# A change to a kernel

A Trainium2 kernel in raw Bass. Each change is traced through the code before it is run; then its result is given, and at the end why.

## The inputs

The reference program's inputs, by name, type and shape:

~~~text
x: float32 [1, 2048, 256]
ctx_1024: float32 [1, 1601, 256]
mask_1x1xSxS2_ik0: int32 [1, 1, 2048, 1601]
L0_attn_Wq: float32 [256, 256]
L0_attn_Wk: float32 [256, 256]
L0_attn_Wv: float32 [256, 256]
L0_attn_q_gamma: float32 [16]
L0_attn_q_beta: float32 [16]
L0_attn_k_gamma: float32 [16]
L0_attn_k_beta: float32 [16]
L0_attn_Wo: float32 [256, 256]
L0_attn_bo: float32 [256]
L0_xattn_Wq: float32 [256, 256]
L0_xattn_bq: float32 [256]
L0_xattn_Wk: float32 [256, 256]
L0_xattn_bk: float32 [256]
L0_xattn_Wv: float32 [256, 256]
L0_xattn_bv: float32 [256]
L0_xattn_Wo: float32 [256, 256]
L0_xattn_bo: float32 [256]
L0_ffn_weight: float32 [256, 256]
L0_ffn_bias: float32 [256]
L1_attn_w_attn: float32 [768, 256]
L1_attn_b_attn: float32 [768]
L1_attn_w_proj: float32 [256, 256]
L1_attn_b_proj: float32 [256]
L1_attn_w_fc: float32 [1024, 256]
L1_attn_b_fc: float32 [1024]
L1_attn_w_mlp_proj: float32 [256, 1024]
L1_attn_b_mlp_proj: float32 [256]
L1_xattn_q_w: float32 [256, 256]
L1_xattn_q_b: float32 [256]
L1_xattn_k_w: float32 [256, 256]
L1_xattn_k_b: float32 [256]
L1_xattn_v_w: float32 [256, 256]
L1_xattn_v_b: float32 [256]
L1_xattn_o_w: float32 [256, 256]
L1_xattn_o_b: float32 [256]
L1_ffn_gate_w: float32 [8, 256]
L1_ffn_gate_bias: float32 [8]
L1_ffn_w1: float32 [8, 512, 256]
L1_ffn_w2: float32 [8, 256, 512]
L1_ffn_w3: float32 [8, 512, 256]
L1_ffn_sw1: float32 [512, 256]
L1_ffn_sw2: float32 [256, 512]
L1_ffn_sw3: float32 [512, 256]
~~~

## The kernel

This version passes the check below. Parts that the changes do not touch are left out, as marked.

~~~python
from contextlib import ExitStack, contextmanager
import numpy as np
import concourse.bass as bass
from concourse import mybir
F32 = mybir.dt.float32
BF16 = mybir.dt.bfloat16
F16 = mybir.dt.float16
F32R = mybir.dt.float32r
I32 = mybir.dt.int32
I16 = mybir.dt.int16
FP8 = mybir.dt.float8e4
ALU = mybir.AluOpType
# ... lines 13 to 16 left out
S = 2048
# ... lines 18 to 64 left out
def attention_phase(nc, e, keys, causal, masked, loads, query, key, value, ahead, projection, normed, eps, kept=None,
# ... lines 66 to 76 left out
    wide = not causal and not masked
# ... lines 78 to 98 left out
    lead = (0.46 if masks_ahead else 0.36 if causal else 0.28 if not masked else 0.21) * sum(width)
# ... lines 100 to 105 left out
    before = {n: share[ring[i - 1]] if i else 0 for i, n in enumerate(ring)}
    early_units = share[ns - 1]
    with ExitStack() as held, phase(nc) as sem:
# ... lines 109 to 116 left out
        s_ready, exp_done, pv_done = sem("s_ready"), sem("exp_done"), sem("pv_done")
# ... lines 118 to 185 left out
        with nc.Block() as block:
# ... lines 187 to 230 left out
                    sp.dma_start(e.rd[8 * c:8 * c + 8].rearrange("h (a n) -> (h a) n", n=P), sums[c]).then_inc(rec_out, 16)
                def load_inverse(c):
                    sp.wait_ge(rec_out, 16 * (c + 1))
                    sp.wait_ge(s_ready, (14 + c) * ns)
                    for a in range(0, S, HALF):
                        src = e.rd[8 * c:8 * c + 8, a:a + HALF].unsqueeze(0).broadcast_to([HD, 8, HALF])
                        sp.dma_start(rec[c][:, a:a + HALF], src).then_inc(rec_in[c], 16)
                for dst, src in loads:
                    sp.dma_start(dst, src).then_inc(loaded, 16)
                for dst, src in ahead:
                    sp.dma_start(dst, src).then_inc(ahead_in, 16)
                if reach_of is not None:
                    for c in range(NC):
                        sp.dma_start(stacks[1 + c].bitcast(F32)[:, 0:S2], reach_of[c * P:(c + 1) * P, :]).then_inc(reach_in, 16)
                set_units(0)
                for i in range(0, len(work), 2):
                    store(sp, i)
                    if i == n_first + 2:
                        stored_until(sp, n_first)
                        load(0)
                stored_until(sp, len(work))
                if reach_of is not None:
                    sp.wait_ge(reaches, NC)
                for b in (1, 2):
                    set_units(b)
                load(1)
                for c in range(NC):
                    sp.dma_start(w_out[:, c, :], projection[c * P:(c + 1) * P].rearrange("(h d) o -> d h o", d=HD)).then_inc(o_weights_in, 16)
                place_max(0)
                for h in range(H):
                    if h + 2 < H:
                        load(h + 2)
                    if h:
                        keep_out(h - 1)
                    if h == 14:
                        load_inverse(0)
                    if h + 1 < H:
                        place_max(h + 1)
                    if h >= 2:
                        for dst, src in later[2 * h - 4:2 * h - 2]:
                            sp.dma_start(dst, src).then_inc(later_in, 16)
                    if h == 9:
                        load_sums(0)
                    elif h == 11:
                        store_inverse(0)
                load_sums(1)
                store_inverse(1)
                load_inverse(1)
                for half in range(2):
                    place_last(sp, half, (0, 1))
                if later:
                    sp.wait_ge(later_in, 16 * len(later))
                sp.wait_ge(ahead_in, 16 * len(ahead))
                sp.wait_ge(pv_done, H * nk)
                if masks_ahead:
                    sp.wait_ge(mask_chain, 4 * NT + 8 * NT2)
                first = 0 if scale_next is None else 4
                for dst, src in prefetch[:first]:
                    sp.dma_start(dst, src).then_inc(weights_in, 16)
                for dst, src in prefetch[first:]:
                    sp.dma_start(dst, src).then_inc(fetched, 16)
                if first:
                    sp.wait_ge(weights_in, 16 * first)
                if prefetch:
                    sp.wait_ge(fetched, 16 * len(prefetch[first:]))
            @block.gpsimd
            def _(pool):
                for i in range(1, len(work), 2):
                    store(pool, i)
                if reach_of is not None:
                    pool.wait_ge(reaches, NC)
                    nc.gpsimd.partition_all_reduce(e.reach, e.reach, P, RMAX).then_inc(reaches, 1)
                pool.wait_ge(ahead_in, 16 * len(ahead))
                if v_bias:
                    if loads:
                        pool.wait_ge(loaded, 16 * len(loads))
                    shift = e.bv_row.rearrange("p (h d) -> p h d", h=H)
                    for t, (a, n) in enumerate(k_tiles):
                        pool.wait_ge(v_kept, t + 1)
                        nc.gpsimd.tensor_tensor(e.values[0:n, t, :, 0:HD], e.values[0:n, t, :, 0:HD],
                                                shift[0:n], ALU.add).then_inc(v_shifted, 1)
                def add_bias(t):
                    nc.gpsimd.tensor_tensor(residual[:, t, :], e.x_nat[:, t, :], e.b_row, ALU.add).then_inc(biased, 1)
                if not select:
                    pool.wait_ge(exp_done, 1)
                    for t in range(NT):
                        add_bias(t)
                if masks_ahead:
                    pool.wait_ge(front_made, len(front))
                    chain = Chain(pool, mask_chain)
                    pieces = []
                    for t in range(NT):
                        wide = tiles(S2, -(-S2 // 4))
                        pieces += [("mask", t, P, wide[0:2]), ("mask", t, P, wide[2:4])]
                        if t < NT2:
                            wide = tiles(S, CH)
                            pieces += [("maskT", t, min(P, S2 - t * P), wide[0:2]), ("maskT", t, min(P, S2 - t * P), wide[2:4])]
                    stages = [e.mask_stage[:, i * HALF:(i + 1) * HALF] for i in range(2)]
                    read_by = []
                    def fetch(i):
                        name, t, rows, cut = pieces[i]
                        start, end = cut[0][0], cut[-1][0] + cut[-1][1]
                        if i >= 2:
                            pool.wait_ge(mask_chain, read_by[i - 2])
                        nc.gpsimd.dma_start(stages[i % 2].bitcast(I32)[0:rows, 0:end - start],
                                            e.d[name][t * P:t * P + rows, start:end]).then_inc(mask_in[i % 2], 16)
                    fetch(0)
                    for i, (name, t, rows, cut) in enumerate(pieces):
                        if i + 1 < len(pieces):
                            fetch(i + 1)
                        pool.wait_ge(mask_in[i % 2], 16 * (i // 2 + 1))
                        for a, n in cut:
                            stage = stages[i % 2][0:rows, a - cut[0][0]:a - cut[0][0] + n]
                            if name == "mask":
                                chain.link(nc.gpsimd.tensor_scalar(e.mask_add[:, t, a:a + n], stage.bitcast(I32), 0.0, MASKED,
                                                                   ALU.is_equal, ALU.mult))
                            else:
                                chain.link(nc.gpsimd.tensor_scalar(stage, stage.bitcast(I32), 0.0, None, ALU.is_equal))
                                chain.link(nc.gpsimd.tensor_copy(e.mask_one[0:rows, t, a:a + n], stage, saturate=False))
                        read_by.append(chain.n)
                if select:
                    for h in range(H):
                        for n, (kt, rows, half, first, diagonal, last) in enumerate(slots):
                            if diagonal:
                                pool.wait_ge(exp_done, h * ns + n + 1)
                                crossed = e.prob[(h * nk + kt) % P_SLOTS][:, kt * P:(kt + 1) * P]
                                nc.gpsimd.affine_select(crossed, crossed, [[1, P]], ALU.is_ge, 0.0, base=0,
                                                        channel_multiplier=-1).then_inc(selected, 1)
                        for t in range(2 * h, min(2 * h + 2, NT)):
                            add_bias(t)
                if scale_next is not None:
                    pool.wait_ge(weights_in, 16 * 4)
                    scale_weights(nc, e, scale_next)
            @block.scalar
            def _(act):
                def copy_out(h):
                    act.wait_ge(pv_done, (h + 1) * nk)
                    if h >= 2:
                        act.wait_ge(o_out[h % 2], 80 * (h // 2))
                    nc.scalar.activation(e.osb[h % 2], O_PS, ACT.Copy).then_inc(o_copied, 1)
                def cut_high(i):
                    (w, bias, src), dst, o, a, n = work[i]
                    act.wait_ge(front_made, place["cut", i] + 1)
                    if i >= SLOTS:
                        act.wait_ge(stored[i % SLOTS], 16 * (i // SLOTS))
                    nc.scalar.activation(parts[:, i % SLOTS, 0, 0:n], front_bank(("cut", i))[:, 0:n], ACT.Identity,
                                         bias=0.0 if bias is None else bias[:, o:o + 1]).then_inc(high, 1)
                if loads:
                    act.wait_ge(loaded, 16 * len(loads))
                for kind, i in front:
                    if kind == "cut":
                        cut_high(i)
                    else:
                        n = k_tiles[i][1]
                        act.wait_ge(front_made, place[kind, i] + 1)
                        source = front_bank((kind, i))[0:n, 0:D].rearrange("p (h d) -> p h d", h=H)
                        nc.scalar.activation(e.values[0:n, i, :, 0:HD], source, ACT.Copy).then_inc(v_kept, 1)
                for h in range(H):
                    for n, (kt, rows, half, first, diagonal, last) in enumerate(slots):
                        g = h * ns + n
                        tile = h * nk + kt
                        act.wait_ge(s_ready, g + 1)
                        if tile >= P_SLOTS:
                            act.wait_ge(pv_done, tile - P_SLOTS + 1)
                        nc.scalar.activation(e.prob[tile % P_SLOTS][0:rows, half * HALF + first:(half + 1) * HALF],
                                             S_PS(g)[0:rows, first:HALF], ACT.Exp,
                                             scale=e.exp_scale[0:rows, layer:layer + 1]).then_inc(exp_done, 1)
                        if n == 0 and h:
                            copy_out(h - 1)
                copy_out(H - 1)
                nc.scalar.activation(e.std, e.eps5.broadcast_to([P, NT]), ACT.Sqrt).then_inc(rooted, 1)
                act.wait_ge(rooted, 1)
                for half in range(2):
                    place_last(act, half, (2, 3))
                for g in range(NT // 4):
                    four = slice(4 * g, 4 * g + 4)
                    act.wait_ge(measured, g + 1)
                    nc.scalar.activation(e.std[:, four], e.mv[:, four, 1], ACT.Sqrt, bias=eps).then_inc(rooted, 1)
                    if kept is not None and g < OPENED // 2:
                        for t in range(4 * g, 4 * g + 4, 2):
                            both = e.ps[:, PAIR_BANKS[t // 2], :].rearrange("p (t c) -> p t c", t=2)
                            nc.scalar.activation(kept[:, t:t + 2, :], both, ACT.Copy)
                    act.wait_ge(centre, 2 * g + 2)
                    for t in range(4 * g, 4 * g + (4 if g < 3 else 2)):
                        nc.scalar.activation(normed[:, t, :], total(t), ACT.Identity, scale=e.rstd[:, t:t + 1],
                                             bias=shift[:, t:t + 1]).then_inc(normed_sem, 1)
                    if g:
                        act.wait_ge(turned_back, 2 * g - 1)
                        nc.scalar.activation(e.xT[:, 0, (g - 1) * CH:g * CH], e.ps[:, PAIR_BANKS[2 * g - 2], :], ACT.Copy)
                act.wait_ge(turned_back, 2 * g + 1)
                nc.scalar.activation(e.xT[:, 0, g * CH:(g + 1) * CH], e.ps[:, PAIR_BANKS[2 * g], :], ACT.Copy)
            @block.tensor
            def _(pe):
                def bank_free(f):
                    if f >= FRONT:
                        held_by, which = front[f - FRONT]
                        pe.wait_ge(low if held_by == "cut" else v_kept, which + 1)
                def made(kind, i):
                    bank_free(place[kind, i])
                    bank = front_bank((kind, i))
                    (w, bias, src), dst, o, a, n = work[i]
                    if w is None:
                        for t in range(n // P):
                            at, place_of = bank[:, t * P:(t + 1) * P], a // P + t
                            rows = slice(place_of * 2 * D + src * D + o * P, place_of * 2 * D + src * D + (o + 1) * P)
                            nc.tensor.matmul(at, e.rot_own[:, rows], e.ident, start=True, stop=False)
                            last = nc.tensor.matmul(at, e.rot_added[:, 2 * place_of + src, :], e.ident, start=False, stop=True)
                    else:
                        for c in range(NC):
                            last = nc.tensor.matmul(bank[:, 0:n], w[:, c, o * P:(o + 1) * P],
                                                    src[:, c, a:a + n], start=(c == 0), stop=(c == NC - 1))
                    last.then_inc(front_made, 1)
                def value_part(t, c):
                    (a, n), bank = k_tiles[t], front_bank(("value", t))
                    if c == 0:
                        bank_free(place["value", t])
                    part = nc.tensor.matmul(bank[0:n, 0:D], v_source[:, c, a:a + n], v_weights[:, c, :],
                                            start=(c == 0), stop=(c == NC - 1))
                    if c == NC - 1:
                        part.then_inc(front_made, 1)
                def unit(h, u):
                    t, piece, a, w, diagonal, count = units[u]
                    g, b = h * nu + u, h % 3
                    if u == 0:
                        pe.wait_ge(stack_in[b], 192 * (h // 3 + 1))
                    if g >= M_BANKS:
                        pe.wait_ge(unit_used, g - M_BANKS + 1)
                    bank, first = e.ps[:, g % M_BANKS, :], g % 2 * ROWS
                    rows = slice(first, first + KQ)
                    for i in range(count):
                        for j in range(4):
                            at = (t + i) * P + 32 * j
                            last = nc.tensor.matmul(bank[quarter(j), i * w:i * w + w], qs[b][rows, at:at + 32],
                                                    ks[b][rows, a:a + w], start=True, stop=True)
                    last.then_inc(unit_ready, 1)
                def scores(h, n):
                    kt, rows, half, first, diagonal, _ = slots[n]
                    diagonal = diagonal and not select
                    g, b = h * ns + n, h % 3
                    if n == 0:
                        pe.wait_ge(max_in, 32 * (h + 1))
                    if g >= 2:
                        pe.wait_ge(exp_done, g - 1)
                    groups = -(-rows // 32)
                    for bank in range(2):
                        lo, hi = max(first, bank * CH), (bank + 1) * CH
                        if lo >= hi:
                            continue
                        crossed = diagonal and lo == first
                        at = bank * ROWS
                        for j in range(groups):
                            last = nc.tensor.matmul(S_PS(g)[quarter(j), lo:hi], ks[b][at:at + KM, kt * P + 32 * j:kt * P + 32 * j + 32],
                                                    qs[b][at:at + KM, half * HALF + lo:half * HALF + hi],
                                                    start=True, stop=not (crossed or masked))
# ... lines 485 to 489 left out
                    if not masked:
# ... lines 491 to 501 left out
                def product(h, n):
                    kt, rows, _, _, _, _ = slots[n]
                    tile = h * nk + kt
                    pe.wait_ge(exp_done, h * ns + n + 1)
# ... lines 506 to 511 left out
                    weights = e.prob[tile % P_SLOTS].rearrange("p (b j q) -> p b j q", j=4, q=P)
# ... lines 513 to 561 left out
                for n in range(2):
                    scores(0, n)
                    if masked:
                        mask_scores(0, n)
                for h in range(H):
                    for n in range(ns):
# ... lines 568 to 576 left out
                        if masked and h * ns + n + 2 < H * ns:
# ... lines 578 to 590 left out
                pe.wait_ge(exp_done, H * ns)
# ... lines 592 to 608 left out
            def _(dve):
# ... lines 610 to 620 left out
                def unit(h, u):
# ... lines 622 to 632 left out
                    elif masked:
# ... lines 634 to 781 left out
def rope_phase(nc, e, more, arena_end, product_names, bias_names):
# ... lines 783 to 786 left out
    with phase(nc) as sem, nc.sbuf_tensor(f"turning_{nc.next_id()}", [P, 4 * ROW + 4 * P], F32) as turning:
# ... lines 788 to 798 left out
        later += [(wide[:, i * P:(i + 1) * P], e.d[n]) for i, n in enumerate(("masked", "upper"))]
# ... lines 800 to 1739 left out
def build(nc, dram, out):
    e = Env()
    e.d, e.out = dram, out
    with ExitStack() as ctx, ExitStack() as early:
# ... lines 1744 to 1756 left out
        e.xT = halves(sb("xT", NC * S))
# ... lines 1758 to 1793 left out
        e.prob = [m[:, i * S:(i + 1) * S] for m in flat for i in range(2)]
# ... lines 1795 to 1891 left out
        def cross(names, masked, layer, later=(), prefetch=()):
            wo, bo = names[6:]
            attention_phase(nc, e, S2, False, masked, [],
# ... lines 1895 to 1932 left out
def constants():
# ... lines 1934 to 1939 left out
    return {
        "ident": np.eye(P, dtype=f), "masked": f(MASKED) * np.eye(P, dtype=f),
# ... lines 1942 to 1974 left out
~~~

## The check

Each version is built for the chip and then run in the instruction-level simulator with its race detector on. The run must end, and the outputs must be finite and agree with the reference within bounds. A version can fail by a data race, a semaphore race, a deadlock, NaN or inf, wrong values, a read of memory that it has not written, or a refusal by the build. The simulator fills memory that was never written with NaN and refuses most reads of bytes that still belong to an earlier tile. The race detector takes semaphore waits and drains, with what follows from them, as order. Queue order serves between TensorE's matmuls and transposes, except in the row-tile case below; on another engine it does not order a compute instruction's write after an earlier compute instruction's read, whatever the distance. It also counts as data races, when nothing orders them, two engines on one PSUM bank and 32-partition quadrant, reads included; two matmuls from different row tiles of one tiling mode into one bank and quadrant; and two Pool instructions in which different Q7 cores both read or both write the same 16 partitions, the cores being counted from each operand's start partition. A wait on an engine's compute instruction covers its earlier compute instructions. Most reads of SBUF or PSUM bytes last written under another tensor's name are refused, padding included.

## Change 1, to the kernel above

~~~diff
--- before.py
+++ after.py
@@ -311,6 +311,9 @@
                                                 shift[0:n], ALU.add).then_inc(v_shifted, 1)
                 def add_bias(t):
                     nc.gpsimd.tensor_tensor(residual[:, t, :], e.x_nat[:, t, :], e.b_row, ALU.add).then_inc(biased, 1)
+                if masked:
+                    pool.wait_ge(exp_done, 1)
+                    nc.gpsimd.tensor_scalar(e.prob[0][:, 0:64], e.prob[0][:, 0:64], 2.0, None, ALU.min)
                 if not select:
                     pool.wait_ge(exp_done, 1)
                     for t in range(NT):
~~~

### Trace

1. The diff has one hunk, in the Pool block of `attention_phase`, after `add_bias` is defined and before `if not select:`. Under `if masked:` it adds `pool.wait_ge(exp_done, 1)` and an in-place `tensor_scalar` with `ALU.min` 2.0 on `e.prob[0][:, 0:64]`. It touches SBUF buffer `prob[0]`, columns 0 to 63 of all 128 partitions, and waits on `exp_done`. It increments no semaphore. No PSUM bank, shape or tag changes.

2. Does the branch run? `masked` is a parameter of `attention_phase`, and `cross(names, masked, layer, ...)` passes one through. The code carries masked paths: `mask_scores(0, n)`, `elif masked:`, `start=True, stop=not (crossed or masked)`, and a Pool chain that builds `mask_add` ahead. The cross calls themselves are left out, but those paths indicate at least one masked phase.

3. Who writes the bytes first? ScalarE writes `e.prob[tile % P_SLOTS][0:rows, half * HALF + first:(half + 1) * HALF]` and increments `exp_done`. For h=0, n=0, g=0 it first waits `s_ready >= 1`. If slot 0 is kt=0, half=0, first=0, then tile=0 and the write covers columns 0 to HALF-1 of `prob[0]`, including 0:64, with `exp_done` becoming 1. The slot list is left out, so that layout is the natural one and not a shown fact. Under it, the new wait orders the Pool read and write after this exp, so the first-write question closes.

4. Is the instruction legal? GpSimd cannot touch PSUM, but `e.prob` is a slice of `flat` buffers that GpSimd already accesses in `affine_select(crossed, crossed, ...)`. A `tensor_scalar` with a `None` second scalar appears in the mask chain: `tensor_scalar(stage, stage.bitcast(I32), 0.0, None, ALU.is_equal)`. Input and output start on the same partition, so each Q7 core keeps its own 16. No refusal is visible.

5. Do the values change? The exponentials follow subtraction of a row maximum, placed by `place_max`, so entries should be about 1 or less. A minimum with 2.0 then leaves them as they are. The arithmetic is harmless, which leaves only the ordering.

6. Who reads `prob[0]` next? TensorE, in `product`: `pe.wait_ge(exp_done, h * ns + n + 1)`. It then uses `weights = e.prob[tile % P_SLOTS].rearrange("p (b j q) -> p b j q", j=4, q=P)`, which views all of `prob[0]`. Pool and PE are both released by `exp_done`. Does PE wait for the Pool write? The new instruction has no `then_inc`, so no semaphore names its completion directly.

7. Could a later Pool increment cover it? A wait on an engine's compute instruction covers its earlier compute instructions, so the candidates are increments after the new line. `biased` comes from `add_bias`, `mask_chain` from the mask chain when `masks_ahead`, and `selected` from the `select` branch. `v_shifted` is incremented before the new line, so a wait on it covers nothing new. Lines 506 to 511 of `product` are left out. The natural waits there are on the values (`v_kept` or `v_shifted`) and on `selected`. `selected` arises only under `select`, which handles the causal diagonal, while `cross` passes causal as `False`. `biased` concerns `residual`, which the score product does not read. No printed line gives PE a wait past the new Pool write.

8. Do the later trips close it? For tile = P_SLOTS, ScalarE overwrites `prob[0]` after `act.wait_ge(pv_done, tile - P_SLOTS + 1)`, that is `pv_done >= 1`. That proves PE finished product tile 0, not that Pool finished its min. The Pool access is therefore unordered with this exp write as well. In a middle trip such as tile = 2*P_SLOTS the same `pv_done` wait applies, and the Pool write is equally unordered. At the last trip nothing in ScalarE's loop waits on Pool either.

9. Could Pool's extra wait deadlock? `exp_done` reaches 1 without Pool's later work when `v_shifted` is already incremented before the new line: the front, scores and exp of slot 0 need `s_ready`, `max_in` and the front semaphores. In the `not select` case the same wait, `pool.wait_ge(exp_done, 1)`, follows at once. It moves nothing later, so this closes.

10. Weighing: the first conflict met is the Pool write of `prob[0][:, 0:64]` against TensorE's read in `product`, both gated only by `exp_done >= 1`. The Trainium skill's architecture page says the engines run in parallel and synchronize only through semaphores, so nothing orders the pair. The second is the same write against ScalarE's refill of slot 0. The values stay harmless, so the forecast is that the race detector reports a data race on SBUF.

Verdict before the run: it fails with a data race (chance of passing: 3 in 100).

### Result

The version failed with a data race.

~~~text
RaceCondition: Single-core race (core 0)
READ(xT) without proper synchronization with prior op WRITE(xT) which is Pool instruction #291, but this READ is only synchronized with Pool instructions through #290.
Prior Instruction I-13743 :  PL TensorScalarPtr wait:S[exp_done_13215]>=1 out=[dt.float32@xT_set:[[4096, 128], [1, 64]]] in=[dt.float32@xT_set:[[4096, 128], [1, 64]], 2] op0=AluOpType.min reverse0=False op1=AluOpType.bypass reverse1=False apply_transpose=False is_tensor_scalar_addr=False is_scalar_tensor_tensor=False is_tensor_tensor_scan=False negate_second_output=False 
Current Instruction I-15755 :  PE Matmult wait:S[v_shifted_13215]>=13 out=[dt.float32@ps_set+3584:[[4096, 17], [1, 512]]] in=[dt.float32@xT_set:[[4096, 128], [512, 4], [1, 128]], dt.float32@vall_set:[[4352, 128], [1, 17]]] start_tensor_calc=True stop_tensor_calc=False tile_size=(128, 32) tile_position=(0, 0) 
~~~

## Trying a fix

Steps 6 and 7 found this. Pool #291 (I-13743) is the new minimum on `prob[0]`, printed as xT; the PE matmul I-15755, waiting for `v_shifted` at 13, is covered only through #290. The minimum needs its own increment, awaited before tile 0 is read.

~~~diff
--- before.py
+++ after.py
@@ -116,4 +116,5 @@
         unit_ready, unit_used, parts_set = sem("unit_ready"), sem("unit_used"), sem("parts_set")
         s_ready, exp_done, pv_done = sem("s_ready"), sem("exp_done"), sem("pv_done")
+        capped = sem("capped")
         front_made, v_kept, o_copied = sem("front_made"), sem("v_kept"), sem("o_copied")
         v_shifted = sem("v_shifted") if value[2] else None
@@ -314,5 +315,5 @@
                 if masked:
                     pool.wait_ge(exp_done, 1)
-                    nc.gpsimd.tensor_scalar(e.prob[0][:, 0:64], e.prob[0][:, 0:64], 2.0, None, ALU.min)
+                    nc.gpsimd.tensor_scalar(e.prob[0][:, 0:64], e.prob[0][:, 0:64], 2.0, None, ALU.min).then_inc(capped, 1)
                 if not select:
                     pool.wait_ge(exp_done, 1)
@@ -507,4 +508,6 @@
                     tile = h * nk + kt
                     pe.wait_ge(exp_done, h * ns + n + 1)
+                    if masked and tile == 0:
+                        pe.wait_ge(capped, 1)
                     if select:
                         pe.wait_ge(selected, tile + 1)
~~~

TensorE now reads tile 0 after the minimum. ScalarE's refill waits for `pv_done`, which follows that product, so step 8's conflict closes too. Pool needs only `exp_done` at 1 and earlier front work, so no cycle is visible. The remaining risks are one more semaphore in the phase, the left-out slot order, and values above 2.0 if the placed maximum is not a true bound. These weigh little. Chance of passing: 88 in 100.

The patched version passed the check.

The run confirms that the increment on the minimum and TensorE's wait for it close the race. The patch cures the fault and keeps the change whole; it was not run on a chip. It gives up any overlap of that minimum with tile 0's product. The forecast's "Pool needs only `exp_done` at 1 and earlier front work" is false: `pool.wait_ge(ahead_in, 16 * len(ahead))` also stands before it. The order after `pv_done` rests on left-out lines.

## Why change 1 failed

The rule comes from the check: a wait on an engine's compute instruction covers its earlier compute instructions, not its later ones. Before the change, in a phase where `select` is off, no printed Pool line writes these columns between ScalarE's exponential and TensorE's read, so `exp_done` from ScalarE sufficed for the weights.

On a chip. The missing order is real there, since the Trainium skill's architecture page has engines synchronize only through semaphores. Whether results would change is unclear: if the entries are at most 2.0, the min writes back the same values, and harm would need a late write over a ScalarE refill (not run).

The trace in hindsight. Steps 6 and 7 decided it. One statement is false: step 10 calls the pair "both gated only by `exp_done >= 1`", but TensorE reads tile 0 first in `product(0, 1)`, which waits for `exp_done` at 2, the message shows that the reader also waits for `v_shifted` at 13, and `pool.wait_ge(ahead_in, 16 * len(ahead))` stands before Pool's write. Step 7 guessed that kind of wait from left-out lines and correctly found it useless, so the conclusion of step 10 stands. Steps 2, 3 and 5 rested on lines not printed. The failing run settles that the branch ran and that TensorE reads these bytes. The patched version passed with the minimum in place, so the outputs stay within bounds, which does not prove that every entry is at most 2.0. The second conflict, Pool's write against ScalarE's refill of slot 0, was reported in neither run. In the patched version it is likely closed through `pv_done`, whose increment is left out.

To carry over. When a change inserts an in-place write on one engine between a producer and its consumer, check that the consumer is ordered after that write, for instance by a wait, its own or one on another engine that it follows, on the increment of the write itself or of a later compute instruction of the same engine; an earlier increment of the same engine, or the producer's own semaphore, does not cover it.
